# A change to a kernel

A Trainium2 kernel in Tile. Each change is traced through the code before it is run; then its result is given, and at the end why.

## The reference

~~~python
import numpy as np
import jax
import jax.numpy as jnp
def _softmax(x, axis=-1):
    return jax.nn.softmax(x, axis=axis)
def _gelu(x):
    return jax.nn.gelu(x, approximate=True)
def _silu(x):
    return jax.nn.silu(x)
def _sigmoid(x):
    return jax.nn.sigmoid(x)
def _layernorm(x, axis=-1, eps=1e-05):
    m = jnp.mean(x, axis=axis, keepdims=True)
    v = jnp.var(x, axis=axis, keepdims=True)
    return (x - m) / jnp.sqrt(v + eps)
def _scatter_add(tgt, idx, src, axis=0):
    return tgt.at[idx].add(src)
def _segment_sum(src, seg, n):
    return jax.ops.segment_sum(src, seg, n)
kernel_name = 'mk_recurrent_d1_jaxref_r4_6749d9'
def setup_inputs(seed: int=0):
    np.random.seed(seed)
    _w = jnp.asarray
    def _L0_attn_setup():
        import jax, jax.numpy as jnp
        import numpy as np
        D_MODEL = 512
        N_HEADS = 16
        HEAD_DIM = D_MODEL // N_HEADS
        SCALE = HEAD_DIM ** (-0.5)
        key = jax.random.key(seed)
        ks = jax.random.split(key, 9)
        B, L, D = (4, 1024, D_MODEL)
        s = 1.0 / np.sqrt(D)
        inp = {'x': jax.random.normal(ks[0], (B, L, D), dtype=jnp.float32)}
        inp['Wq'] = jax.random.normal(ks[1], (D, D), dtype=jnp.float32) * s
        inp['bq'] = jnp.zeros((D,), dtype=jnp.float32)
        inp['Wk'] = jax.random.normal(ks[2], (D, D), dtype=jnp.float32) * s
        inp['bk'] = jnp.zeros((D,), dtype=jnp.float32)
        inp['Wv'] = jax.random.normal(ks[3], (D, D), dtype=jnp.float32) * s
        inp['bv'] = jnp.zeros((D,), dtype=jnp.float32)
        inp['Wo'] = jax.random.normal(ks[4], (D, D), dtype=jnp.float32) * s
        inp['bo'] = jnp.zeros((D,), dtype=jnp.float32)
        return inp
    _L0_attn_in = _L0_attn_setup()
    def _L0_ffn_setup():
        import jax, jax.numpy as jnp
        import numpy as np
        HIDDEN = 512
        INTER = 2048
        SCALE = 64.0
        def fwht(x):
            orig_shape = x.shape
            n = orig_shape[-1]
            x = x.reshape(-1, n)
            h = 1
            while h < n:
                x = x.reshape(-1, n // (2 * h), 2, h)
                a, b = (x[:, :, 0, :], x[:, :, 1, :])
                x = jnp.stack([a + b, a - b], axis=2).reshape(-1, n)
                h *= 2
            return (x / jnp.sqrt(jnp.asarray(n, x.dtype))).reshape(orig_shape)
        key = jax.random.key(seed)
        ks = jax.random.split(key, 8)
        inp = jax.random.normal(ks[0], (4, 512, HIDDEN), dtype=jnp.float32)
        SU_ug = jnp.where(jax.random.bernoulli(ks[1], 0.5, (HIDDEN,)), 1.0, -1.0).astype(jnp.float32)
        SU_dp = jnp.where(jax.random.bernoulli(ks[2], 0.5, (INTER,)), 1.0, -1.0).astype(jnp.float32)
        Wscale_ug = jax.random.uniform(ks[3], (2 * INTER,), jnp.float32, 0.5, 1.5)
        Wscale_dp = jax.random.uniform(ks[4], (HIDDEN,), jnp.float32, 0.5, 1.5)
        W_up = jax.random.normal(ks[5], (INTER, HIDDEN), dtype=jnp.float32) * 0.02
        W_gate = jax.random.normal(ks[6], (INTER, HIDDEN), dtype=jnp.float32) * 0.02
        W_down = jax.random.normal(ks[7], (HIDDEN, INTER), dtype=jnp.float32) * 0.02
        return {'input': inp, 'SU_ug': SU_ug, 'SU_dp': SU_dp, 'Wscale_ug': Wscale_ug, 'Wscale_dp': Wscale_dp, 'W_up': W_up, 'W_gate': W_gate, 'W_down': W_down}
    _L0_ffn_in = _L0_ffn_setup()
    _d = {'L0_attn_x': _L0_attn_in['x'], 'L0_attn_Wq': _L0_attn_in['Wq'], 'L0_attn_bq': _L0_attn_in['bq'], 'L0_attn_Wk': _L0_attn_in['Wk'], 'L0_attn_bk': _L0_attn_in['bk'], 'L0_attn_Wv': _L0_attn_in['Wv'], 'L0_attn_bv': _L0_attn_in['bv'], 'L0_attn_Wo': _L0_attn_in['Wo'], 'L0_attn_bo': _L0_attn_in['bo'], 'L0_ffn_SU_ug': _L0_ffn_in['SU_ug'], 'L0_ffn_SU_dp': _L0_ffn_in['SU_dp'], 'L0_ffn_Wscale_ug': _L0_ffn_in['Wscale_ug'], 'L0_ffn_Wscale_dp': _L0_ffn_in['Wscale_dp'], 'L0_ffn_W_up': _L0_ffn_in['W_up'], 'L0_ffn_W_gate': _L0_ffn_in['W_gate'], 'L0_ffn_W_down': _L0_ffn_in['W_down']}
    _x0 = _d['L0_attn_x']
    _d['L0_attn_x'] = jax.random.normal(jax.random.fold_in(jax.random.key(seed), 1), (8, 512, 512), dtype=_x0.dtype)
    del _x0
    return _d
def reference(L0_attn_x, L0_attn_Wq, L0_attn_bq, L0_attn_Wk, L0_attn_bk, L0_attn_Wv, L0_attn_bv, L0_attn_Wo, L0_attn_bo, L0_ffn_SU_ug, L0_ffn_SU_dp, L0_ffn_Wscale_ug, L0_ffn_Wscale_dp, L0_ffn_W_up, L0_ffn_W_gate, L0_ffn_W_down):
    def _L0_attn_ref(x, Wq, bq, Wk, bk, Wv, bv, Wo, bo):
        import jax, jax.numpy as jnp
        import numpy as np
        D_MODEL = 512
        N_HEADS = 16
        HEAD_DIM = D_MODEL // N_HEADS
        SCALE = HEAD_DIM ** (-0.5)
        B, L, D = x.shape
        H, Hd = (N_HEADS, HEAD_DIM)
        q = jnp.einsum('bld,ed->ble', x, Wq) + bq
        k = jnp.einsum('bld,ed->ble', x, Wk) + bk
        v = jnp.einsum('bld,ed->ble', x, Wv) + bv
        phi_q = jax.nn.elu(q) + 1.0
        phi_k = jax.nn.elu(k) + 1.0
        phi_q = phi_q.reshape(B, L, H, Hd)
        phi_k = phi_k.reshape(B, L, H, Hd)
        v = v.reshape(B, L, H, Hd)
        kv_sum = jnp.cumsum(phi_k * v, axis=1)
        context = (phi_q * kv_sum).reshape(B, L, D) * SCALE
        return jnp.einsum('bld,ed->ble', context, Wo) + bo
    def _L0_ffn_ref(input, SU_ug, SU_dp, Wscale_ug, Wscale_dp, W_up, W_gate, W_down):
        import jax, jax.numpy as jnp
        import numpy as np
        HIDDEN = 512
        INTER = 2048
        SCALE = 64.0
        def fwht(x):
            orig_shape = x.shape
            n = orig_shape[-1]
            x = x.reshape(-1, n)
            h = 1
            while h < n:
                x = x.reshape(-1, n // (2 * h), 2, h)
                a, b = (x[:, :, 0, :], x[:, :, 1, :])
                x = jnp.stack([a + b, a - b], axis=2).reshape(-1, n)
                h *= 2
            return (x / jnp.sqrt(jnp.asarray(n, x.dtype))).reshape(orig_shape)
        n = SU_ug.shape[0]
        x = input.reshape(-1, n)
        x = fwht(x * SU_ug) / SCALE
        x_up = x @ W_up.T * (Wscale_ug[:INTER] * SCALE)
        x_gate = x @ W_gate.T * (Wscale_ug[INTER:] * SCALE)
        x = jax.nn.silu(x_gate) * x_up
        x = fwht(x * SU_dp) / SCALE
        x = x @ W_down.T * (Wscale_dp * SCALE)
        return x.reshape(input.shape)
    x = L0_attn_x
    xn = _layernorm(x, axis=-1)
    s = _L0_attn_ref(xn, L0_attn_Wq, L0_attn_bq, L0_attn_Wk, L0_attn_bk, L0_attn_Wv, L0_attn_bv, L0_attn_Wo, L0_attn_bo)
    g = _silu(_L0_ffn_ref(xn, L0_ffn_SU_ug, L0_ffn_SU_dp, L0_ffn_Wscale_ug, L0_ffn_Wscale_dp, L0_ffn_W_up, L0_ffn_W_gate, L0_ffn_W_down))
    x = x + s * g
    return x
_drawn_inputs = setup_inputs
def setup_inputs(seed=0):
    import zlib
    import numpy as np
    out = dict(_drawn_inputs(seed))
    spreads = {'L0_attn_bq': (0.0, 0.305),
     'L0_attn_bk': (0.0, 0.281),
     'L0_attn_bv': (0.0, 0.1),
     'L0_attn_bo': (0.0, 0.8)}
    factors = {}
    for name, (base, spread) in spreads.items():
        noise = np.random.default_rng([zlib.crc32(name.encode()), seed]).standard_normal(out[name].shape)
        drawn = base * np.exp(spread * noise) if base else spread * noise
        out[name] = jnp.asarray(drawn.astype(out[name].dtype))
    for name, factor in factors.items():
        out[name] = (out[name] * factor).astype(out[name].dtype)
    return out
~~~

## The kernel

This version passes the check below. Parts that the changes do not touch are left out, as marked.

~~~python
from contextlib import ExitStack, contextmanager
import concourse.bass as bass
import concourse.tile as tile
from concourse import mybir
from concourse.masks import make_identity
from concourse._compat import with_exitstack
F32 = mybir.dt.float32
AF = mybir.ActivationFunctionType
ALU = mybir.AluOpType
PSUM = bass.MemoryType.PSUM
DRAM = bass.MemoryType.DRAM
P1, P2, P7, P3, P4, P5, P6 = range(7)
# ... lines 13 to 28 left out
):
    nc = tc.nc
    P = 128
    B, L, D = x.shape
    FF = wup_t.shape[1]
    KD = D // P
    NT = L // P
    NF = FF // P
    NG = NF // 2
    NU = NG // 2
    H = L // 2
    EPS = 1e-5
    QSCALE = 32 ** -0.5
    const = ctx.enter_context(tc.tile_pool(name="const", bufs=1))
    xop = ctx.enter_context(tc.tile_pool(name="xop", bufs=1))
    hop = ctx.enter_context(tc.tile_pool(name="hop", bufs=2))
    wpool = ctx.enter_context(tc.tile_pool(name="wpool", bufs=4))
    xin = ctx.enter_context(tc.tile_pool(name="xin", bufs=1))
    t8 = ctx.enter_context(tc.tile_pool(name="t8", bufs=6))
    snap = ctx.enter_context(tc.tile_pool(name="snap", bufs=6))
    small = ctx.enter_context(tc.tile_pool(name="small", bufs=2))
    ps = ctx.enter_context(tc.tile_pool(name="ps", bufs=2, space=PSUM))
    dram = ctx.enter_context(tc.tile_pool(name="dram", bufs=1, space=DRAM))
    @contextmanager
    def background(behind=150):
        at = tc.cur_priority
        tc.cur_priority = at + behind
        yield
        tc.cur_priority = at
    cols_sb = const.tile([P, cols.shape[1]], F32, tag="cols", name="cols_sb")
    offs = {}
    at = 0
    for name, n in (
        ("bq", KD), ("bk", KD), ("bv", KD), ("su_ug", KD),
        ("su_dp", NF), ("w_up", NF), ("w_gate", NF),
    ):
        offs[name] = at
# ... lines 66 to 73 stand in the diff
    su_ug = const.tile([P, KD], F32, tag="su_ug", name="su_ug")
    su_dp = const.tile([P, NF], F32, tag="su_dp", name="su_dp")
    def load_x(b, t=None, parts=1):
        if t is None:
            t = xin.tile([P, 3, 7, P], F32, tag="x", name=f"x_{b}")
            t = t.rearrange("p c s e -> p (c s e)")[:, : NT * D].rearrange("p (n d) -> p n d", n=NT)
        n = NT // parts
        for i in range(0, NT, n):
# ... lines 82 to 85 left out
    def layernorm(b, xt, parts=1):
        n = NT // parts
        for i in range(0, NT, n):
            mv = small.tile([P, n, 2], F32, tag="mv", name=f"mv_{b}_{i}")
            for t in range(n):
                st = small.tile([P, 6], F32, tag="st", name=f"st_{b}_{i}_{t}")
# ... lines 92 to 102 left out
    def transposed(b, xt, xo):
        s = b % 2
        for t in range(NT):
            pt = ps.tile([P, KD, P], F32, tag="t", name=f"pt_{b}_{t}")
# ... lines 107 to 110 left out
            if s == 0:
                nc.scalar.copy(o[:, P1 : P2 + 1], pt.rearrange("p (h j) t -> p h j t", h=2))
            else:
                b12, b22 = pt[:, 0:2], pt[:, 2:4]
                nc.scalar.copy(o[:, P3], b22)
                nc.vector.tensor_tensor(o[:, P5], b12, o[:, P1], ALU.subtract)
                nc.vector.tensor_tensor(o[:, P6], b22, o[:, P5], ALU.subtract)
                nc.vector.tensor_tensor(o[:, P7], o[:, P3], b12, ALU.subtract)
        if s == 1:
            o = xo[:, :, 0:4]
            nc.vector.tensor_tensor(o[:, P4], o[:, P2], o[:, P6], ALU.subtract)
    def inner_tokens(xo):
        nc.vector.tensor_tensor(xo[:, :, P5], xo[:, :, P7], xo[:, :, P1], ALU.subtract)
        nc.vector.tensor_tensor(xo[:, :, P6], xo[:, :, P3], xo[:, :, P5], ALU.subtract)
        nc.vector.tensor_tensor(xo[:, :, P4], xo[:, :, P2], xo[:, :, P6], ALU.subtract)
    def inner_t3(xo, factors):
        for i in factors:
            nc.vector.tensor_tensor(xo[:, i, P7], xo[:, i, P3], xo[:, i, P7], ALU.subtract)
    def encode_tokens(eng, o):
        eng.tensor_tensor(o[..., P5, :], o[..., P7, :], o[..., P1, :], ALU.subtract)
        eng.tensor_tensor(o[..., P6, :], o[..., P3, :], o[..., P5, :], ALU.subtract)
# ... lines 132 to 141 stand in the diff
        return wpool.tile([P, 2, 7, P], F32, tag="w", name=f"w_{name}")
    def keep_w(name, w):
        d = dram.tile([P, 2 * 7 * P], F32, tag=f"d_{name}", name=f"d_{name}")
        nc.sync.dma_start(d, w.rearrange("p j s e -> p (j s e)"))
# ... lines 146 to 157 stand in the diff
        for a in range(2):
            tiles = src[:, c0 + a * dc : c0 + a * dc + P].rearrange("(n p) e -> p n e", p=P)
            for b in range(2):
                n = n0 + b * dn
# ... lines 162 to 167 stand in the diff
        d = inner[u][:, :, ("gate", "up").index(m)]
        def store(c, t):
            nc.sync.dma_start(d[:, :, c, :], t)
        store(P1, w0[:, 0])
        store(P2, w0[:, 1])
        store(P4, w1[:, 1])
        t = xin.tile([P, 3, 7, P], F32, tag="x", name=f"s_{m}_{u}")
        nc.vector.tensor_tensor(t[:, 0], w1[:, 0], w1[:, 1], ALU.add)
        store(P5, t[:, 0])
        nc.vector.tensor_tensor(t[:, 1], t[:, 0], w0[:, 0], ALU.subtract)
        store(P6, t[:, 1])
        nc.vector.tensor_tensor(t[:, 2], w0[:, 1], t[:, 1], ALU.subtract)
        store(P3, t[:, 2])
        def s3():
            with background():
                nc.vector.tensor_tensor(t[:, 0], w0[:, 0], w1[:, 0], ALU.subtract)
                store(P7, t[:, 0])
        at(7, s3)
    agenda = []
    now = [0, 0]
    def at(place, fn):
# ... lines 189 to 208 stand in the diff
                    start=(first and k == 0), stop=(k == n - 1), skip_group_check=True,
                )
        def snapshot(what, i):
# ... lines 212 to 274 stand in the diff
        sums = {}
        def product(p, i, first):
            for lane in range(2):
                nc.tensor.matmul(
                    p[:, lane], w[:, lane, i, :], x[:, i, :],
                    start=(first and lane == 0), stop=True, skip_group_check=True,
                )
        def read(what, m, q):
            s = snap.tile([P, 2, H], F32, tag="s", name=f"{what}_{name}")
            if add is None:
                nc.scalar.copy(s, px)
            else:
                nc.vector.tensor_tensor(s, px, add[:, m, :, q], ALU.add)
            return s
        def p1():
            product(px, P1, True)
            sums["a"] = read("sa", 0, 0)
        def p2():
            product(py, P2, True)
            nc.vector.tensor_tensor(out[:, 0, :, 0], sums["a"], py, ALU.add)
        def p7():
            product(pz, P7, True)
        def p6():
            product(px, P6, False)
            sums["b"] = read("sb", 1, 0)
        def p5():
            product(px, P5, False)
            sums["c"] = read("sc", 1, 1)
            nc.vector.tensor_tensor(out[:, 1, :, 1], sums["c"], pz, ALU.add)
        def p3():
            product(px, P3, False)
            if add is None:
                nc.scalar.copy(out[:, 0, :, 1], px)
            else:
                nc.vector.tensor_tensor(out[:, 0, :, 1], px, add[:, 0, :, 1], ALU.add)
        def p4():
            product(pz, P4, False)
            nc.vector.tensor_tensor(out[:, 1, :, 0], sums["b"], pz, ALU.add)
            if done:
                done()
        for place, fn in ((0, p1), (2, p2), (3, p7), (4, p6), (8, p5), (12, p3), (13, p4)):
# ... lines 316 to 319 left out
    def attention(p, xo, get_w):
        co = hop.tile([P, 2, 7, L], F32, tag="h", name=f"co_{p}")
        def project(m, g, then):
# ... lines 323 to 325 left out
            def whole(px):
                nc.scalar.activation(r[:, 0, 1], px, AF.Identity, bias=b[0])
                then(r)
# ... lines 329 to 338 left out
        def heads(g):
# ... lines 340 to 343 left out
            def with_v(v):
                k = phi["k"]
                for h in range(2):
                    nc.gpsimd.tensor_tensor(v[:, h], v[:, h], k[:, h], ALU.mult)
                    for s in range(2):
                        nc.vector.tensor_tensor_scan(
                            k[:, h, s], ones.to_broadcast([P, L]), v[:, h, s], 0.0, ALU.mult, ALU.add
                        )
            def with_q(q):
                k = phi["k"]
                elu_plus_one(q, f"q_{p}_{g}")
                for h in range(2):
                    nc.vector.scalar_tensor_tensor(
                        co[:, g, h : h + 3 : 2, :], k[:, h], QSCALE, q[:, h], ALU.mult, ALU.mult
                    )
                encode_tokens(nc.gpsimd, co[:, g])
            project("k", g, with_k)
            project("v", g, with_v)
            project("q", g, with_q)
        for g in range(2):
# ... lines 364 to 390 stand in the diff
        def with_gate(px):
            nc.scalar.activation(g[:, 0, 0], g[:, 0, 0], AF.Silu, scale=col("w_gate", f))
            nc.scalar.activation(g[:, 0, 1], px, AF.Silu, scale=col("w_gate", f))
            nc.scalar.activation(g[:, 1], g[:, 1], AF.Silu, scale=col("w_gate", f + NG))
        group(
            f"gate_{p}_{f}", [w[:, 0], w[:, 1]], x_rhs(xo),
            (g[:, 0, 0], g[:, 1, 0], g[:, 1, 1]), with_gate,
        )
        return g
    def up(p, f, g, xo, ho, get_w):
        w = get_w("up", f)
        r = t8.tile([P, 2, 2, L], F32, tag="t", name=f"u_{p}_{f}")
        def with_up(px):
            nc.gpsimd.tensor_tensor(ho[:, P1], g[:, 0, 0], r[:, 0, 0], ALU.mult)
            nc.vector.tensor_tensor(ho[:, P7], g[:, 0, 1], px, ALU.mult)
            nc.gpsimd.tensor_tensor(ho[:, P2 : P3 + 1 : 2], g[:, 1], r[:, 1], ALU.mult)
            encode_tokens(nc.gpsimd, ho)
        group(
            f"up_{p}_{f}", [w[:, 0], w[:, 1]], x_rhs(xo),
            (r[:, 0, 0], r[:, 1, 0], r[:, 1, 1]), with_up,
        )
    def hidden_unit(p, u, xo, ho, get_w, last):
        def new(name):
            return t8.tile([P, 2, 2, 2, H], F32, tag="t", name=f"{name}_{p}_{u}")
        def outer(i, out, add=None, done=None):
            w = get_w("gu", (u, i))
            block_product(f"gu_{p}_{u}_{i}", w, xo[:, i], out, add, done)
        def whole(t, lane):
            return t[:, :, lane].rearrange("p m q t -> p m (q t)")
        def sub(eng, c, a, b):
            eng.tensor_tensor(ho[:, :, c], ho[:, :, a], ho[:, :, b], ALU.subtract)
        def gated(t, a, s, eng):
            g = whole(t, 0)
            for m in range(2):
                nc.scalar.activation(g[:, m], g[:, m], AF.Silu, scale=col("w_gate", u + m * NU + a * NG))
            eng.tensor_tensor(ho[:, :, (P1, P7, P2, P3)[2 * a + s]], g, whole(t, 1), ALU.mult)
        eng = nc.vector if last else nc.gpsimd
        ra, rv, ru1 = new("a"), new("v"), new("u1")
        rest = {}
        def with_u1():
            rest["u3"] = r = new("u3")
            for m in range(2):
                nc.gpsimd.tensor_tensor(r[:, m], ru1[:, m], rv[:, m], ALU.add)
        def with_r():
            for m in range(2):
                nc.gpsimd.tensor_tensor(rv[:, m], rv[:, m], rr[:, m], ALU.add)
            gated(rv, 1, 1, nc.gpsimd)
        def with_c12():
            gated(rest["u3"], 0, 1, eng)
            sub(eng, P5, P7, P1)
            sub(eng, P6, P3, P5)
            sub(eng, P7, P3, P7)
        def with_c21():
            gated(ru1, 1, 0, eng)
            sub(eng, P4, P2, P6)
        outer(P1, ra)
        outer(P5, rv)
        outer(P6, ru1, ra, with_u1)
        outer(P2, ra, ra, lambda: gated(ra, 0, 0, nc.gpsimd))
        rr = new("r")
        outer(P7, rr, ru1, with_r)
        while "u3" not in rest:
# ... lines 453 to 501 stand in the diff
        eng.tensor_tensor(d[:, :, 0], s[:, :, 0], s[:, :, 1], ALU.add)
        eng.tensor_tensor(d[:, :, 1], s[:, :, 0], s[:, :, 1], ALU.subtract)
    def folded_w(name, src, f):
        w = raw_w(f"{name}_{f}", src, 0, 2, 1, f * P, NG * P)
        places = (slice(P1, P7 + 1, 2), slice(P2, P4 + 1, 3))
        rs = []
        def butterflies():
            t = t8.tile([P, 2, 2, 2, 2, P], F32, tag="t", name=f"r_{name}_{f}")
            r2, r = t[:, 0], t[:, 1]
            rs.append(r)
            a, b = (w[:, :, place, :] for place in places)
            nc.vector.tensor_tensor(r2[:, 0], a, b, ALU.add)
            nc.vector.tensor_tensor(r2[:, 1], a, b, ALU.subtract)
            nc.vector.tensor_tensor(r[:, :, 0], r2[:, :, 0], r2[:, :, 1], ALU.add)
            nc.vector.tensor_tensor(r[:, :, 1], r2[:, :, 0], r2[:, :, 1], ALU.subtract)
        def fold():
            for b in range(2):
                p = ps.tile([P, 2, 2, P], F32, tag="t", name=f"pw_{name}_{f}_{b}")
                tc.keep_in_program_order(
                    nc.tensor.matmul(
                        p.rearrange("p j a e -> p (j a e)"), had,
                        rs[0][:, b].rearrange("p j a e -> p (j a e)"), start=True, stop=True,
                    )
                )
                for j in range(2):
                    nc.scalar.activation(
                        w[:, j, places[b], :], p[:, j], AF.Copy, scale=su_ug[:, 2 * b + j : 2 * b + j + 1]
                    )
            encode_weights(nc.vector, w)
            folded[name, f] = w
            if f >= NU:
                with background():
                    inner_w(name, f - NU, folded[name, f - NU], w)
        return w, [(10, butterflies), (5, fold)]
    folded = {}
    wd_f = dram.tile([FF, D], F32, tag="wd_f", name="wd_f")
# ... lines 538 to 543 stand in the diff
        butterfly(nc.vector, r, r2, 1)
        return r
    def fold_down(o, r):
        for a in range(NF // 4):
            p = ps.tile([P, 4, P], F32, tag="t", name=f"pwd_{o}_{a}")
            tc.keep_in_program_order(
                nc.tensor.matmul(
                    p.rearrange("p c e -> p (c e)"), had,
                    r[:, 4 * a : 4 * a + 4].rearrange("p c e -> p (c e)"), start=True, stop=True,
                )
            )
            for c in range(4):
                nc.scalar.activation(
# ... lines 557 to 583 stand in the diff
        for u in range(NU):
            if p == 0:
                queue += [(p, m, f) for m in ("gate", "up") for f in (u, u + NU)]
# ... lines 587 to 625 stand in the diff
        s = src.rearrange("p (a t h) -> p a t h", t=2, h=1 << i)
        d = dst.rearrange("p (a t h) -> p a t h", t=2, h=1 << i)
        nc.gpsimd.tensor_tensor(d[:, :, 0, :], s[:, :, 0, :], s[:, :, 1, :], ALU.add)
        nc.gpsimd.tensor_tensor(d[:, :, 1, :], s[:, :, 0, :], s[:, :, 1, :], ALU.subtract)
        src = dst
    xo = xop.tile([P, 7, 7, H], F32, tag="xo", name="xo_0")
    for b in range(2):
        layernorm(b, xs[b], parts=2)
# ... lines 634 to 652 stand in the diff
                inner_tokens(xo)
        co = attention(p, xo, get_w)
        if p:
            inner_t3(xo, (P1, P5, P6, P2, P7))
            at(9, lambda: inner_t3(xo, (P3, P4)))
        more = p + 1 < B // 2
        hos = []
        def next_x():
            xs = [load_x(2 * p + 2), load_x(2 * p + 3)]
            for s in range(2):
                layernorm(2 * p + 2 + s, xs[s])
            return xs
# ... lines 665 to 673 stand in the diff
            else:
                ho = hop.tile([P, 2, 7, L], F32, tag="h", name=f"ho_{p}_{u}")
                hidden_unit(p, u, xo, ho, get_w, u % 2 == 1)
                if u == 0:
                    project_out(p, co, get_w)
            hos.append(ho)
# ... lines 680 to 699 stand in the diff
    import concourse.bacc as bacc
    from concourse.bass_utils import run_bass_kernel_spmd
    a = {k[3:]: np.asarray(v) for k, v in inputs.items()}
    def columns(v):
        return v.reshape(-1, 128).T
    laid = {
        "x": a["attn_x"],
        "wq_t": a["attn_Wq"].T,
        "wk_t": a["attn_Wk"].T,
        "wv_t": a["attn_Wv"].T,
        "wo_t": a["attn_Wo"].T,
# ... lines 711 to 727 left out
    for name, v in laid.items():
        v = np.ascontiguousarray(v)
        arrays[f"in_{name}_dram"] = v
        args.append(
            nc.dram_tensor(f"in_{name}_dram", v.shape, mybir.dt.from_np(v.dtype), kind="ExternalInput").ap()
        )
    args.append(nc.dram_tensor("out_0_dram", _OUT, F32, kind="ExternalOutput").ap())
# ... lines 735 to 738 left out
~~~

## The check

Each version is built for the chip and then run in the instruction-level simulator with its race detector on. The run must end, and the outputs must be finite and agree with the reference within bounds. A version can fail by a data race, a semaphore race, a deadlock, NaN or inf, wrong values, a read of memory that it has not written, or a refusal by the build. The simulator fills memory that was never written with NaN and refuses most reads of bytes that still belong to an earlier tile. Tile gives a tile its slot at its first write; tiles of one tag take their slots in the order in which the code first writes them, while other ready work may be reordered; a deadlock over slots is found when the kernel is built.

## Change 1, to the kernel above

~~~diff
--- before.py
+++ after.py
@@ -66,8 +66,8 @@
         at += n
     def col(name, i, n=1):
         return cols_sb[:, offs[name] + i : offs[name] + i + n]
-    bo_c = const.tile([P, KD], F32, tag="bo_c", name="bo_c")
-    wsc_c = const.tile([P, KD], F32, tag="wsc_c", name="wsc_c")
+    bo_r = const.tile([P, D], F32, tag="bo_r", name="bo_r")
+    wsc_r = const.tile([P, P], F32, tag="wsc_r", name="wsc_r")
     ident = const.tile([P, P], F32, tag="ident", name="ident")
     had = const.tile([P, P], F32, tag="had", name="had")
     ones = const.tile([P, 1], F32, tag="ones", name="ones")
@@ -132,10 +132,11 @@
         eng.tensor_tensor(o[..., P4, :], o[..., P2, :], o[..., P6, :], ALU.subtract)
         eng.tensor_tensor(o[..., P7, :], o[..., P3, :], o[..., P7, :], ALU.subtract)
     def encode_weights(eng, w):
-        eng.tensor_tensor(w[:, :, P5, :], w[:, :, P7, :], w[:, :, P4, :], ALU.add)
-        eng.tensor_tensor(w[:, :, P6, :], w[:, :, P5, :], w[:, :, P1, :], ALU.subtract)
-        eng.tensor_tensor(w[:, :, P3, :], w[:, :, P2, :], w[:, :, P6, :], ALU.subtract)
-        eng.tensor_tensor(w[:, :, P7, :], w[:, :, P1, :], w[:, :, P7, :], ALU.subtract)
+        w = w.rearrange("p j s e -> p s j e") if len(w.shape) == 4 else w
+        eng.tensor_tensor(w[:, P5], w[:, P7], w[:, P4], ALU.add)
+        eng.tensor_tensor(w[:, P6], w[:, P5], w[:, P1], ALU.subtract)
+        eng.tensor_tensor(w[:, P3], w[:, P2], w[:, P6], ALU.subtract)
+        eng.tensor_tensor(w[:, P7], w[:, P1], w[:, P7], ALU.subtract)
     kept = {}
     inner = {}
     def new_w(name):
@@ -146,12 +147,18 @@
         kept[name] = d
         return w
     def stream_w(name):
-        w = new_w(name)
-        if isinstance(name, tuple):
-            u, i = name
+        w = new_w("%s_%s" % (name[0], name[1] if type(name[1]) is int else "%d_%d" % name[1]))
+        if name[0] == "gu":
+            u, i = name[1]
             nc.sync.dma_start(w, inner[u][:, i])
+        elif name[0] == "down":
+            h, i = name[1]
+            w = by_factor(w, 4)
+            nc.sync.dma_start(w, wd[h][:, i])
         else:
-            nc.sync.dma_start(w.rearrange("p j s e -> p (j s e)"), kept[name])
+            nc.sync.dma_start(flat(w), kept["%s_%d" % name])
+            if name[0] == "o":
+                w = by_factor(w)
         return w
     def raw_w(name, src, n0, dn, step, c0, dc):
         w = new_w(name)
@@ -162,6 +169,28 @@
                 place = (P1, P2, P7, P4)[2 * a + b]
                 nc.sync.dma_start(w[:, :, place, :], tiles[:, n : n + step + 1 : step])
         return w
+    def flat(w):
+        return w.rearrange("p j s e -> p (j s e)")
+    def by_factor(w, n=1):
+        w = flat(w) if len(w.shape) == 4 else w
+        w = w[:, : 7 * n * 2 * P] if n == 1 else w[:, : n * 2 * P]
+        return w.rearrange("p (s e) -> p s e", e=2 * P)
+    def rows_w(w, src, n0, dn):
+        for a in range(2):
+            for b in range(2):
+                n = n0 + b * dn
+                nc.sync.dma_start(
+                    w[:, (P1, P2, P7, P4)[2 * a + b]], src[n * P : (n + 1) * P, a * 2 * P : (a + 1) * 2 * P]
+                )
+    wd = [dram.tile([P, 7, 4, 2 * P], F32, tag=f"d_down_{h}", name=f"d_down_{h}") for h in range(2)]
+    def down_w(u, j):
+        t = t8.tile([P, 2, 7, P], F32, tag="t", name=f"wd_{u}_{j}")
+        w = by_factor(t)
+        rows_w(w, wd_f, u + NU * j, NG)
+        def encode():
+            encode_weights(nc.vector, w)
+            nc.sync.dma_start(wd[u // 2][:, :, 2 * (u % 2) + j], w)
+        at(8, encode)
     def inner_w(m, u, w0, w1):
         if u not in inner:
             inner[u] = dram.tile([P, 7, 2, 7, P], F32, tag=f"d_gu_{u}", name=f"d_gu_{u}")
@@ -189,20 +218,22 @@
         agenda.append((now[0] + place, now[1], fn))
         now[1] += 1
     def advance(n):
-        now[0] += n
-        while agenda and min(agenda)[0] < now[0]:
+        end = now[0] + n
+        while agenda and min(agenda)[0] < end:
             step = min(agenda, key=lambda e: e[:2])
             agenda.remove(step)
+            now[0] = max(now[0], step[0])
             step[2]()
+        now[0] = end
     def drain():
         advance(max([0] + [e[0] + 1 - now[0] for e in agenda]))
     def bank(tag, name, n):
         return ps.tile([P, n, L // n], F32, tag=tag, bufs={"px": 3, "py": 1, "pz": 2}[tag], name=f"{tag}_{name}")
-    def group(name, ws, rhs, dst, then, bias=(None, None), early=None, at_x=None, add=False, done=None):
+    def group(name, ws, rhs, dst, then, bias=(None, None)):
         n = len(ws)
         u = n
-        def product(p, i, first, ks=None):
-            for k in ks or range(n):
+        def product(p, i, first):
+            for k in range(n):
                 r = rhs(k, i)
                 nc.tensor.matmul(
                     p.rearrange("p a t -> p (a t)") if len(r.shape) == 2 else p, ws[k][:, i, :], r,
@@ -212,63 +243,117 @@
             s = snap.tile([P, L], F32, tag="s", name=f"{what}_{name}")
             b = bias[min(i, 1)]
             p = px.rearrange("p a t -> p (a t)")
-            if add:
-                nc.vector.tensor_tensor(s, p, dst[i], ALU.add)
-            elif b is None:
+            if b is None:
                 nc.scalar.copy(s, p)
             else:
                 nc.scalar.activation(s, p, AF.Identity, bias=b)
             return s
         def output(i, s, p):
             nc.vector.tensor_tensor(dst[i], s, p.rearrange("p a t -> p (a t)"), ALU.add)
-            if done:
-                done(i)
         px, py, pz = (bank(t, name, 2) for t in ("px", "py", "pz"))
         sums = {}
-        def p1(ks=None):
-            product(px, P1, True, ks)
-            if ks is None or n - 1 in ks:
-                sums["a"] = snapshot("sa", 0)
+        def p1():
+            product(px, P1, True)
+            sums["a"] = snapshot("sa", 0)
         def p2():
             product(py, P2, True)
             output(0, sums["a"], py)
         def p6():
             product(px, P6, False)
             sums["b"] = snapshot("sb", 1)
-        def p7(ks=None):
-            product(pz, P7, True, ks)
+        def p7():
+            product(pz, P7, True)
         def p5():
             product(px, P5, False)
             sums["c"] = snapshot("sc", 2)
             output(2, sums["c"], pz)
         def p3():
             product(px, P3, False)
-            if at_x:
-                at_x(px.rearrange("p a t -> p (a t)"))
         def p4():
             product(pz, P4, False)
             output(1, sums["b"], pz)
-            if then:
-                then(px.rearrange("p a t -> p (a t)"))
-        if early:
-            a, b = range(early), range(early, n)
-            at(0, lambda: p1(a))
-            at(u, lambda: p7(a))
-            late = max([u] + [e[0] - now[0] for e in agenda])
-            at(late, lambda: p1(b))
-            at(late, lambda: p7(b))
-            at(late, p6)
-            at(late + u, p2)
-            at(late + 2 * u, p5)
-        else:
-            at(0, p1)
-            at(u, p2)
-            at(3 * u, p6)
-            at(5 * u, p7)
-            at(6 * u, p5)
+            then(px.rearrange("p a t -> p (a t)"))
+        at(0, p1)
+        at(u, p2)
+        at(3 * u, p6)
+        at(5 * u, p7)
+        at(6 * u, p5)
         at(9 * u, p3)
         at(11 * u, p4)
         advance(7 * u)
+        between()
+    def token_groups(name, n, tok, wts, dst, add=None, early=None, done=None):
+        px, py, pz = {}, {}, {}
+        sums, ws = {}, {}
+        def product(p, i, g, first, ks=None):
+            if i not in ws:
+                ws[i] = wts(i)
+            for k in ks or range(n):
+                t = tok(k, i)
+                for c in range(2):
+                    nc.tensor.matmul(
+                        p[:, c], t[:, (2 * g + c) * P : (2 * g + c + 1) * P], ws[i](k),
+                        start=(first and k == 0 and c == 0), stop=(k == n - 1), skip_group_check=True,
+                    )
+        def read(what, o, a, s, g):
+            if o is None:
+                o = snap.tile([P, 2, 2 * P], F32, tag="s", name=f"{what}_{name}_{g}")
+            if add is None:
+                nc.scalar.copy(o, px[g])
+            else:
+                nc.vector.tensor_tensor(o, px[g], add(a, s, g), ALU.add)
+            return o
+        def output(o, p, a, s, g):
+            nc.vector.tensor_tensor(dst(a, s, g), o, p, ALU.add)
+            if done:
+                done(a, s, g)
+        def p1(g, ks=None):
+            if g not in px:
+                px[g] = bank("px", f"{name}_{g}", 2)
+            product(px[g], P1, g, True, ks)
+            if ks is None or n - 1 in ks:
+                sums["a", g] = read("sa", None, 0, 0, g)
+        def p7(g, ks=None):
+            if g not in pz:
+                pz[g] = bank("pz", f"{name}_{g}", 2)
+            product(pz[g], P7, g, True, ks)
+        def p2(g):
+            py[g] = bank("py", f"{name}_{g}", 2)
+            product(py[g], P2, g, True)
+            output(sums["a", g], py[g], 0, 0, g)
+        def p6(g):
+            product(px[g], P6, g, False)
+            sums["b", g] = read("sb", None, 1, 0, g)
+        def p5(g):
+            product(px[g], P5, g, False)
+            s = read("sc", None, 1, 1, g)
+            output(s, pz[g], 1, 1, g)
+        def p3(g):
+            product(px[g], P3, g, False)
+            read("", dst(0, 1, g), 0, 1, g)
+            if done:
+                done(0, 1, g)
+        def p4(g):
+            product(pz[g], P4, g, False)
+            output(sums["b", g], pz[g], 1, 0, g)
+        steps = [(p, g) for p in (p1, p7) for g in range(2)]
+        place = 0
+        if early:
+            a, b = range(early), range(early, n)
+            for p, g in steps:
+                at(place, lambda p=p, g=g: p(g, a))
+                place += early
+            place = max([place] + [e[0] - now[0] for e in agenda])
+            for p, g in steps:
+                at(place, lambda p=p, g=g: p(g, b))
+                place += n - early
+            steps = []
+        steps += [(p2, 0), (p6, 0), (p2, 1), (p6, 1)]
+        steps += [(p, g) for p in (p5, p3, p4) for g in range(2)]
+        for p, g in steps:
+            at(place, lambda p=p, g=g: p(g))
+            place += n
+        advance(place)
         between()
     def block_product(name, w, x, out, add, done):
         px, py, pz = (bank(t, name, 2) for t in ("px", "py", "pz"))
@@ -364,27 +449,26 @@
             heads(g)
         return co
     def put_by(name, t):
-        d = dram.tile([P, 4 * L], F32, tag=f"d_{name}", name=f"d_{name}")
-        nc.sync.dma_start(d, t.rearrange("p o s t -> p (o s t)"))
+        d = dram.tile([P, NT * D], F32, tag=f"d_{name}", name=f"d_{name}")
+        nc.sync.dma_start(d, t.rearrange("p n d -> p (n d)"))
         kept[name] = d
     def fetch(name):
-        t = t8.tile([P, 2, 2, L], F32, tag="t", name=name)
-        nc.sync.dma_start(t.rearrange("p o s t -> p (o s t)"), kept[name])
+        t = t8.tile([P, NT, D], F32, tag="t", name=name)
+        nc.sync.dma_start(t.rearrange("p n d -> p (n d)"), kept[name])
         return t
+    def block(t, a, g):
+        return t[:, 2 * g : 2 * g + 2, a * 2 * P : (a + 1) * 2 * P]
     def project_out(p, co, get_w):
-        def out_tiles(g):
-            w = get_w("o", g)
-            b = (bo_c[:, g : g + 1], bo_c[:, g + 2 : g + 3])
-            r = t8.tile([P, 2, 2, L], F32, tag="t", name=f"o_{p}_{g}")
-            def whole(px):
-                nc.scalar.activation(r[:, 0, 1], px, AF.Identity, bias=b[0])
-                put_by(f"s_{p}_{g}", r)
-            group(
-                f"o_{p}_{g}", [w[:, 0], w[:, 1]], lambda k, i: co[:, k, i, :],
-                (r[:, 0, 0], r[:, 1, 0], r[:, 1, 1]), whole, b,
-            )
-        for g in range(2):
-            out_tiles(g)
+        ws = [get_w("o", k) for k in range(2)]
+        r = [t8.tile([P, NT, D], F32, tag="t", name=f"o_{p}_{s}") for s in range(2)]
+        def bias(a, s, g):
+            return bo_r[:, a * 2 * P : (a + 1) * 2 * P].unsqueeze(1).to_broadcast([P, 2, 2 * P])
+        token_groups(
+            f"o_{p}", 2, lambda k, i: co[:, k, i, :], lambda i: lambda k: ws[k][:, i],
+            lambda a, s, g: block(r[s], a, g), bias,
+        )
+        for s in range(2):
+            put_by(f"s_{p}_{s}", r[s])
     def gate(p, f, xo, get_w):
         w = get_w("gate", f)
         g = t8.tile([P, 2, 2, L], F32, tag="t", name=f"g_{p}_{f}")
@@ -453,49 +537,38 @@
             advance(1)
         outer(P3, rest["u3"], rest["u3"], with_c12)
         outer(P4, ru1, rr, with_c21)
-    def down(p, half, hos, get_w, ds, ss):
-        def out_tiles(g):
-            ws = [get_w("down", (g, 2 * half + k)) for k in range(2)]
-            wl = [ws[k // 2][:, k % 2] for k in range(4)]
-            places = ((0, 0), (1, 0), (1, 1))
-            eng = (nc.gpsimd, nc.vector)[g]
-            if half:
-                d, r = ds[g], ss[g]
-            else:
-                d = t8.tile([P, 2, 2, L], F32, tag="t", name=f"dn_{p}_{g}")
-            def gated(o, s):
-                nc.scalar.activation(
-                    d[:, o, s], d[:, o, s], AF.Silu, scale=wsc_c[:, g + 2 * o : g + 2 * o + 1]
+    def down(p, half, hos, get_w, ds=None, ss=None, ys=None):
+        if half == 0:
+            ds = [t8.tile([P, NT, D], F32, tag="t", name=f"dn_{p}_{s}") for s in range(2)]
+        parts = {}
+        def gated(a, s, g):
+            d, r, y = (block(t[s], a, g) for t in (ds, ss, ys))
+            nc.scalar.activation(d, d, AF.Silu)
+            last = p == B // 2 - 1 and (a, s) == (1, 0)
+            (nc.vector if last else nc.gpsimd).tensor_tensor(r, r, d, ALU.mult)
+            nc.vector.tensor_tensor(y, y, r, ALU.add)
+            parts[s, g] = parts.get((s, g), 0) + 1
+            if parts[s, g] == 2:
+                nc.sync.dma_start(
+                    out[2 * p + s, 2 * g * P : (2 * g + 2) * P].rearrange("(n p) d -> p n d", p=P),
+                    ys[s][:, 2 * g : 2 * g + 2],
                 )
-                eng.tensor_tensor(r[:, o, s], r[:, o, s], d[:, o, s], ALU.mult)
-            def at_x(px):
-                if half == 0:
-                    nc.scalar.copy(d[:, 0, 1], px)
-                else:
-                    nc.vector.tensor_tensor(d[:, 0, 1], d[:, 0, 1], px, ALU.add)
-                    gated(0, 1)
-            group(
-                f"dn_{p}_{half}_{g}", wl, lambda k, i: hos[k // 2][:, k % 2, i, :],
-                [d[:, o, s] for o, s in places],
-                None if half else (lambda px: put_by(f"d_{p}_{g}", d)),
-                early=(None if g else 3 if p == 0 else 2), at_x=at_x, add=(half == 1),
-                done=(lambda i: gated(*places[i])) if half else None,
-            )
-        for g in range(2):
-            out_tiles(g)
+        def wts(i):
+            w = get_w("down", (half, i))
+            return lambda k: w[:, k]
+        def at_ds(a, s, g):
+            return block(ds[s], a, g)
+        token_groups(
+            f"dn_{p}_{half}", 4, lambda k, i: hos[k // 2][:, k % 2, i, :], wts, at_ds,
+            at_ds if half else None, 3 if p == 0 else 2, gated if half else None,
+        )
+        if half == 0:
+            for s in range(2):
+                put_by(f"d_{p}_{s}", ds[s])
     def load_y(p, s):
         y = t8.tile([P, NT, D], F32, tag="t", name=f"y_{p}_{s}")
         nc.sync.dma_start(y, x[2 * p + s].rearrange("(n p) d -> p n d", p=P))
         return y
-    def finish(p, ss, ys):
-        for s in (1, 0):
-            for t in range(NT):
-                y = ys[s][:, t]
-                pt = ps.tile([P, KD, P], F32, tag="t", name=f"po_{p}_{s}_{t}")
-                for o in range(KD):
-                    nc.tensor.transpose(pt[:, o, :], ss[o % 2][:, o // 2, s, t * P : (t + 1) * P], ident)
-                nc.vector.tensor_tensor(y, y, pt.rearrange("p o t -> p (o t)"), ALU.add)
-                nc.sync.dma_start(out[2 * p + s, t * P : (t + 1) * P, :], y)
     def butterfly(eng, dst, src, h):
         s = src.rearrange("p (a t h) e -> p a t (h e)", t=2, h=h)
         d = dst.rearrange("p (a t h) e -> p a t (h e)", t=2, h=h)
@@ -538,6 +611,8 @@
     def butterflies_down(o, rs):
         r, r2 = rs[:, o % 2], rs[:, 2]
         nc.sync.dma_start(r, wdown_t[:, o * P : (o + 1) * P].rearrange("(c p) e -> p c e", p=P))
+        nc.sync.dma_start(wsc_r, wscale_dp[o * P : (o + 1) * P].partition_broadcast(P))
+        nc.vector.tensor_tensor(r, r, wsc_r.unsqueeze(1).to_broadcast([P, NF, P]), ALU.mult)
         butterfly(nc.vector, r2, r, 8)
         butterfly(nc.vector, r, r2, 4)
         butterfly(nc.vector, r2, r, 2)
@@ -557,27 +632,25 @@
                     r[:, 4 * a + c], p[:, c], AF.Copy, scale=su_dp[:, 4 * a + c : 4 * a + c + 1]
                 )
         nc.sync.dma_start(wd_f[:, o * P : (o + 1) * P].rearrange("(c p) e -> p c e", p=P), r)
-    sources = {"q": wq_t, "k": wk_t, "v": wv_t, "o": wo_t}
+    sources = {"q": wq_t, "k": wk_t, "v": wv_t}
     def first_w(m, g):
         if m == "gate":
             return folded_w(m, wgate_t, g)
         if m == "up":
             return folded_w(m, wup_t, g)
-        if m == "down":
-            og, u = g
-            name, eng = f"down_{og}_{u}", nc.vector
-            w = raw_w(name, wd_f, u, NG, NU, og * P, 2 * P)
+        name, eng = f"{m}_{g}", nc.gpsimd
+        if m == "o":
+            t = new_w(name)
+            w = by_factor(t)
+            rows_w(w, wo_t, g, 2)
         else:
-            name, eng = f"{m}_{g}", nc.gpsimd
-            w = raw_w(name, sources[m], 0, 2, 1, g * P, 2 * P)
+            t = w = raw_w(name, sources[m], 0, 2, 1, g * P, 2 * P)
         def encode():
             encode_weights(eng, w)
-            keep_w(name, w)
+            keep_w(name, t)
         return w, [(5, encode)]
     def later_w(m, g):
-        if m == "gu":
-            return stream_w(g), []
-        return stream_w(f"down_{g[0]}_{g[1]}" if m == "down" else f"{m}_{g}"), []
+        return stream_w((m, g)), []
     queue = []
     for p in range(B // 2):
         queue += [(p, m, g) for g in range(2) for m in ("k", "v", "q")]
@@ -587,39 +660,44 @@
             else:
                 queue += [(p, "gu", (u, i)) for i in (P1, P5, P6, P2, P7, P3, P4)]
             if u == 0:
-                at_o = len(queue) - (3 if p == 0 else 0)
+                at_o = len(queue) - (2 if p == 0 else 0)
                 queue[at_o:at_o] = [(p, "o", 0), (p, "o", 1)]
             if u % 2:
-                queue += [(p, "down", (g, u - 1 + k)) for g in range(2) for k in range(2)]
+                queue += [(p, "down", (u // 2, i)) for i in (P1, P7, P2, P6, P5, P3, P4)]
     ahead = []
-    last = {}
     def ask(n):
         while queue and len(ahead) < n:
             p, m, g = queue.pop(0)
-            w, steps = (first_w if p == 0 else later_w)(m, g)
-            ahead.append(((m, g), w, steps))
+            w, steps = (first_w if p == 0 and m != "down" else later_w)(m, g)
+            ahead.append({"key": (m, g), "w": w, "steps": steps, "traced": 0, "asked": 0, "place": 0})
+    def step_of(e):
+        def step():
+            if e["traced"] < len(e["steps"]):
+                e["traced"] += 1
+                e["steps"][e["traced"] - 1][1]()
+        return step
     def get_w(m, g):
         ask(3)
-        key, w, steps = ahead.pop(0)
-        assert key == (m, g), (key, m, g)
-        while steps:
-            steps.pop(0)[1]()
-        for i, (key, _, steps) in enumerate(ahead):
-            left = 1 + (i > 0 and key[0] != "down")
-            while steps and len(steps) >= left:
-                place, step = steps.pop(0)
-                last[key] = max(now[0] + place, last.get(key, 0) + 4)
-                at(last[key] - now[0], step)
+        e = ahead.pop(0)
+        w = e["w"]
+        assert e["key"] == (m, g), (e["key"], m, g)
+        for _ in e["steps"]:
+            step_of(e)()
+        for i, e in enumerate(ahead):
+            left = i > 0 and e["key"][0] != "o"
+            while e["asked"] < len(e["steps"]) - left:
+                e["place"] = max(now[0] + e["steps"][e["asked"]][0], e["place"] + 4)
+                at(e["place"] - now[0], step_of(e))
+                e["asked"] += 1
         return w
     xs = [
         load_x(b, hop.tile([P, 2, 7, D], F32, tag="h", name=f"x_{b}")[:, 0, :NT], parts=2)
         for b in range(2)
     ]
     nc.scalar.dma_start(cols_sb, cols)
-    nc.scalar.dma_start(bo_c, bo.rearrange("(c p) -> p c", p=P))
-    nc.scalar.dma_start(wsc_c, wscale_dp.rearrange("(c p) -> p c", p=P))
+    nc.scalar.dma_start(bo_r, bo.partition_broadcast(P))
     make_identity(nc, ident)
-    had2 = const.tile([P, P], F32, tag="had2", name="had2")
+    had2 = t8.tile([P, P], F32, tag="t", name="had2")
     src = ident
     for i in range(7):
         dst = had if i % 2 == 0 else had2
@@ -634,19 +712,23 @@
         transposed(b, xs[b], xo)
     nc.vector.memset(ones, 1.0)
     nc.vector.tensor_scalar(su_ug, col("su_ug", 0, KD), D ** -0.5, None, ALU.mult)
-    nc.vector.tensor_tensor(su_dp, col("su_dp", 0, NF), col("w_up", 0, NF), ALU.mult)
-    nc.vector.tensor_scalar(wsc_c, wsc_c, FF ** -0.5, None, ALU.mult)
+    nc.vector.scalar_tensor_tensor(
+        su_dp, col("su_dp", 0, NF), FF ** -0.5, col("w_up", 0, NF), ALU.mult, ALU.mult
+    )
     rs = hop.tile([P, 3, NF, P], F32, tag="h", name="rd")
     rd = {}
     groups = [0]
+    plan = {}
+    for o, (a, b) in enumerate(((0, 2), (4, 6), (6, 8), (8, 10))):
+        plan.setdefault(a, []).append(lambda o=o: rd.update({o: butterflies_down(o, rs)}))
+        plan.setdefault(b, []).insert(0, lambda o=o: fold_down(o, rd[o]))
+    for n, u, j in ((10, 0, 0), (10, 0, 1), (11, 1, 0), (11, 1, 1), (16, 2, 0), (17, 2, 1), (18, 3, 0), (19, 3, 1)):
+        plan.setdefault(n, []).append(lambda u=u, j=j: down_w(u, j))
     def between():
-        n = groups[0]
+        for step in plan.pop(groups[0], []):
+            with background():
+                step()
         groups[0] += 1
-        if n % 3 == 2 and n // 3 < 4:
-            fold_down(n // 3, rd[n // 3])
-        if n % 3 == 0 and n // 3 < 4:
-            with background():
-                rd[n // 3] = butterflies_down(n // 3, rs)
     for p in range(B // 2):
         if p:
             with background():
@@ -665,9 +747,9 @@
         for u in range(NU):
             if p == 0:
                 gs = [gate(p, u, xo, get_w)]
+                gs.append(gate(p, u + NU, xo, get_w))
                 if u == 0:
                     project_out(p, co, get_w)
-                gs.append(gate(p, u + NU, xo, get_w))
                 ho = hop.tile([P, 2, 7, L], F32, tag="h", name=f"ho_{p}_{u}")
                 for m in range(2):
                     up(p, u + m * NU, gs[m], xo, ho[:, m], get_w)
@@ -680,20 +762,19 @@
             if more and u == (2 if p else 3):
                 xs = next_x()
             if u == 1:
-                down(p, 0, hos, get_w, None, None)
+                down(p, 0, hos, get_w)
                 hos = []
         if more:
             xo = xop.tile([P, 7, 7, H], F32, tag="xo", name=f"xo_{p + 1}")
             for s in range(2):
                 transposed(2 * p + 2 + s, xs[s], xo)
         ds, ss = [], []
-        for g in range(2):
-            ds.append(fetch(f"d_{p}_{g}"))
-            ss.append(fetch(f"s_{p}_{g}"))
-        ys = {s: load_y(p, s) for s in (1, 0)}
-        down(p, 1, hos, get_w, ds, ss)
+        for s in range(2):
+            ds.append(fetch(f"d_{p}_{s}"))
+            ss.append(fetch(f"s_{p}_{s}"))
+        ys = [load_y(p, s) for s in range(2)]
+        down(p, 1, hos, get_w, ds, ss, ys)
         drain()
-        finish(p, ss, ys)
 _OUT = (8, 512, 512)
 def kernel(**inputs):
     import numpy as np
~~~

### Trace

1. Hunks in order.
- Constants: `bo_c` and `wsc_c` become `bo_r` [P,512] and `wsc_r` [P,128].
- `encode_weights` indexes the factor first.
- `stream_w`, `flat`, `by_factor`, `rows_w`, `wd` (two DRAM tiles) and `down_w` (t8) are new or rewritten.
- `advance` moves `now[0]` step by step.
- `group` loses its early, add and done options. `token_groups` is new and uses px, py, pz and snap.
- `put_by`, `fetch`, `project_out` and `down` become token-major. `finish` is removed.
- `butterflies_down` multiplies by the output scale.
- `first_w`, `later_w`, the queue and `get_w` change.
- `had2` moves to t8, and `plan` drives `between`.

2. SBUF space, in bytes per partition.
- hop 2·28672 = 57344, xop 49·256·4 = 50176, wpool 4·7168 = 28672.
- xin 10752, t8 6·8192 = 49152, snap 6·2048 = 12288. These pools make 208384.
- const: cols 64·4 = 256, su_ug 32 padded, su_dp 64, ones 32, ident 512, had 512, bo_r 2048, wsc_r 512, which is 3968.
- The sum is 212352 against about 212,800, leaving about 450. In small, `mv` and `st` take 2·32 each, 128 in all. Lines 92 to 102 may add small tags and are not printed. `had2` as a const would have taken 512 more, and it now shares a t8 slot. The printed total fits narrowly.

3. Strassen algebra in `token_groups`. px holds P1, then +P6, +P5, +P3. pz holds P7, then +P4.
- (0,0) = sa + P2, (1,0) = sb + P7 + P4, (1,1) = sc + P7, (0,1) = px at the end. The old `group` gave the same sums.
- Bias and add indices are sa (0,0), sb (1,0), sc (1,1), p3 (0,1), each matching its destination.
- In half 1, `read("sb")` takes ds(1,0) before `output` overwrites it. The values agree.

4. Roles and shapes. The stationary operand is `t[:, (2g+c)*P : ...]` [128,128], the moving one is 256 columns, and the output is `p[:, c]` [P,256]. Two of those fill one 2 KiB bank. `block(t,a,g)` is [P,2,256], the shape of the bank. Each vector read has one PSUM input.

5. Does the single start suffice? Only k=0, c=0 has start. The Trainium skill's PSUM page says that it clears the whole bank's bits, so c=1 overwrites and k≥1 adds. With early=3 the second call has k=3 only, never start. Both lanes read tokens of the same encoded tile, so nothing printed makes c=1 ready earlier. P6 and P4 pass first=False. Sound.

6. Weight layouts. `rows_w` maps (a,b) to P1, P2, P7, P4, with a the output-column half and b the row half, as `raw_w` did.
- For o, rows g and g+2 match `co[:, k]` with k=g.
- For down, rows u+4j and +8 match `ho[:, m]` of `up(u+m*NU)`. Slot 2(u%2)+j equals k in `hos[k//2][:, k%2]`.
- `by_factor(w)` takes 1792 = 7·256 elements. `by_factor(w,4)` takes 1024, and `wd[h][:, i]` is [P,4,256].

7. Are `wd` reads traced after their writes? Groups in p=0: 0–5 attention, 6 and 7 gates, 8 o, 9 and 10 up, 11–14 unit 1, 15 down, 16–23 units 2 and 3, 24 down.
- The last fold of `wd_f` is at 10, placed by `insert(0)` before the two `down_w` calls at 10.
- `down_w(1,·)` at 11 encodes at +8, inside group 12 (advance 14). `("down",(0,P1))` is first asked by `get_w("up",1)` at 13.
- For half 1 the last is at 19, encoded in group 20 and asked at 22.
All four slots are written by then.

8. Fold buffers: `rs[:, o % 2]` is rewritten at 6 (o=2) after fold 0 at 2, and at 8 (o=3) after fold 1 at 6. rd leaves hop after 10, before `ho_0_1` is written at 13. `wsc_r` is one tile, and Tile orders its next DMA after the multiply.

9. PSUM slots: px 3 + py 1 + pz 2 + t 2 = 8. At o in p=0 the previous gate has p3 at +4 and p4 at +8. The new steps are p1 at 0 and 2, p7 at 4 and 6. px needs three. pz needs a third tile at +6, before the old pz's last use at +8. Does that lock? The old p4 needs only its own banks, `sb` and loaded weights. It is ready work, and may pass the blocked p7(1). Does a `keep_in_program_order` matmul lie between? up0's fold is placed at +14, and `between` 7 has no plan entry. No cycle follows. In down with early=3, p7(1) is at 9, after p4 at 8.

10. wpool, 4 slots. At `get_w("o",1)`: o0, o1, up0 and up4 are wanted, with gate4's tile held until +8. up4's butterflies come at +10, after it. In down the call order P1, P7, P2, P6, P5, P3, P4 equals the queue. At P7 (+6) the P6 load waits for up5's tile, freed by p4 at +8. That order is acyclic.

11. t8, 6 slots. At o: g0, g4, o_0, r_up0, r_up4, o_1 is exactly six. After group 10: g4, u4, r_gate1, r_gate5, wd00, wd01 is six. g1 then takes r_gate1's slot, because `get_w("gate",1)` traces that fold first. In the last down: 2 ds + 2 ss + 2 ys = 6, and no step in it asks for another. The earlier tenants end with the pending p4, which needs no new t8 tile.

12. Is ho complete before its late factors? `place = max([place] + pending)` puts k≥early after every pending step, including the `with_up` or `with_c21` that fills ho. Equal places are ordered by sequence number.

13. Scales: `wscale_dp` multiplies output columns before the Hadamard along rows, which commutes. FF**-0.5 moves into su_dp. `gated` fires for a=0 and a=1 of each (s,g), then stores 256 tokens once. All 4 pairs are stored. The removed `finish` transposes are not needed, since the outputs are token-major.

14. API: `partition_broadcast` and `unsqueeze` have no printed precedent. The shapes they must give, [P,512] and [P,128], [P,2,256] and [P,16,128], are legal broadcast reads, with the DMA source repeating.

15. Weighing: no wrong index, missing write or slot cycle was found. The riskiest new access is the third pz tile at +6 in `project_out`, closed by `at(11 * u, p4)`, whose operands do not depend on it. Space is the second risk, with about 0.3 KiB left. The forecast is a pass.

Verdict before the run: it passes the check (chance of passing: 77 in 100).

### Result

The version passed the check.

## Why change 1 passed

A near version produced NaN or inf:

~~~text
NonfiniteError: d_down_0_92 has 65536 nan elements, 50%
~~~

From that version to this one:

~~~diff
--- before.py
+++ after.py
@@ -219,9 +219,11 @@
         now[1] += 1
     def advance(n):
-        now[0] += n
-        while agenda and min(agenda)[0] < now[0]:
+        end = now[0] + n
+        while agenda and min(agenda)[0] < end:
             step = min(agenda, key=lambda e: e[:2])
             agenda.remove(step)
+            now[0] = max(now[0], step[0])
             step[2]()
+        now[0] = end
     def drain():
         advance(max([0] + [e[0] + 1 - now[0] for e in agenda]))
@@ -664,22 +666,28 @@
                 queue += [(p, "down", (u // 2, i)) for i in (P1, P7, P2, P6, P5, P3, P4)]
     ahead = []
-    last = {}
     def ask(n):
         while queue and len(ahead) < n:
             p, m, g = queue.pop(0)
             w, steps = (first_w if p == 0 and m != "down" else later_w)(m, g)
-            ahead.append(((m, g), w, steps))
+            ahead.append({"key": (m, g), "w": w, "steps": steps, "traced": 0, "asked": 0, "place": 0})
+    def step_of(e):
+        def step():
+            if e["traced"] < len(e["steps"]):
+                e["traced"] += 1
+                e["steps"][e["traced"] - 1][1]()
+        return step
     def get_w(m, g):
         ask(3)
-        key, w, steps = ahead.pop(0)
-        assert key == (m, g), (key, m, g)
-        while steps:
-            steps.pop(0)[1]()
-        for i, (key, _, steps) in enumerate(ahead):
-            left = 1 + (i > 0 and key[0] != "o")
-            while steps and len(steps) >= left:
-                place, step = steps.pop(0)
-                last[key] = max(now[0] + place, last.get(key, 0) + 4)
-                at(last[key] - now[0], step)
+        e = ahead.pop(0)
+        w = e["w"]
+        assert e["key"] == (m, g), (e["key"], m, g)
+        for _ in e["steps"]:
+            step_of(e)()
+        for i, e in enumerate(ahead):
+            left = i > 0 and e["key"][0] != "o"
+            while e["asked"] < len(e["steps"]) - left:
+                e["place"] = max(now[0] + e["steps"][e["asked"]][0], e["place"] + 4)
+                at(e["place"] - now[0], step_of(e))
+                e["asked"] += 1
         return w
     xs = [
@@ -712,8 +720,8 @@
     groups = [0]
     plan = {}
-    for o, (a, b) in enumerate(((0, 2), (5, 7), (7, 9), (9, 11))):
+    for o, (a, b) in enumerate(((0, 2), (4, 6), (6, 8), (8, 10))):
         plan.setdefault(a, []).append(lambda o=o: rd.update({o: butterflies_down(o, rs)}))
         plan.setdefault(b, []).insert(0, lambda o=o: fold_down(o, rd[o]))
-    for n, u, j in ((11, 0, 0), (11, 0, 1), (12, 1, 0), (12, 1, 1), (16, 2, 0), (17, 2, 1), (18, 3, 0), (19, 3, 1)):
+    for n, u, j in ((10, 0, 0), (10, 0, 1), (11, 1, 0), (11, 1, 1), (16, 2, 0), (17, 2, 1), (18, 3, 0), (19, 3, 1)):
         plan.setdefault(n, []).append(lambda u=u, j=j: down_w(u, j))
     def between():
~~~

The place that could most easily break is when the scratch `wd` is filled compared with when it is read. `wd[h][:, i]` is read by `stream_w`, which `ask(3)` traces two weights ahead. `get_w("up", 1)`, opening group 13, therefore already traces the read of `("down", (0, P1))`.

The writes come from `down_w`, through `at(8, encode)`. In this version the plan entries `(11, 1, 0), (11, 1, 1)` run after group 11, so the encodes are traced inside group 12.

The near version has `(12, 1, 0), (12, 1, 1)`. These encodes fall at +8 of group 13, after the read is traced. Unit 0, planned at 11, is already stored. The read covers 128·4·256 = 131072 elements, and unit 1 owns two of the four slots: 65536, the message's 50%. That is half of one factor's read, not half of the whole tile `d_down_0`, which holds seven factors.

Moving the last fold from 11 to 10 keeps `wd_f` complete before `down_w`. The rule, that memory never written is NaN, comes from the check. That a read traced before its write gets no dependency on it follows from the code's order. The message names the tile, not the read. Its count fits one factor, and `P1` is the only factor asked before the encodes: `P7` is asked by `get_w("up", 5)`, after them.

On a chip. No chip run of this version is shown, and a pass in the simulator leaves that open.

The trace in hindsight. The forecast was right. Step 7 decided it: encode "inside group 12", read "asked at 13". Step 15 instead ranked the third pz tile and space as the main risks.
Step 11 is false in "r_gate1 ... is six" and "`get_w("gate",1)` traces that fold first". `get_w("up", 4)` places that fold at +5 of group 10, which advances 14, so it is traced there. Five tiles remain: g4, u4, r_gate5, wd00, wd01.
Its "exactly six" at o is one too many as well: up0's fold at +14 ends r_up0 before o_1 is first written, by `p5` at +16.
Step 8 is off by one group in "is written at 13": `with_up` of `up(p, 1, ...)` runs in `p4`, at +22 from the start of group 13, which is +8 of group 14. Its conclusion stands.
The result settles the doubts of steps 2, 9 and 14: space, the pz slots, and the broadcast calls. Step 2's total rested on left-out lines for small, step 5's lane order partly on a guess, and step 14 on calls with no printed precedent.

To carry over. When weights pass through DRAM scratch with prefetch, compare the group in which the deferred store is traced, including its `at` delay, with the group in which the prefetch traces the first read, not the group that uses the weight.
